# Moving the value path's fourth convolution tap from VectorE to ScalarE plus an accumulating DMA, with the second down-weight load deferred

A Trainium2 kernel in raw Bass, reviewed for correctness before it was run.

## The reference

~~~python
import numpy as np
import jax
import jax.numpy as jnp
def _softmax(x, axis=-1):
    return jax.nn.softmax(x, axis=axis)
def _gelu(x):
    return jax.nn.gelu(x, approximate=True)
def _silu(x):
    return jax.nn.silu(x)
def _sigmoid(x):
    return jax.nn.sigmoid(x)
def _layernorm(x, axis=-1, eps=1e-05):
    m = jnp.mean(x, axis=axis, keepdims=True)
    v = jnp.var(x, axis=axis, keepdims=True)
    return (x - m) / jnp.sqrt(v + eps)
def _scatter_add(tgt, idx, src, axis=0):
    return tgt.at[idx].add(src)
def _segment_sum(src, seg, n):
    return jax.ops.segment_sum(src, seg, n)
kernel_name = 'mk_recurrent_d1_jaxref_r4_53a5fc'
def setup_inputs(seed: int=0):
    np.random.seed(seed)
    _w = jnp.asarray
    def _L0_attn_setup():
        import jax, jax.numpy as jnp
        import numpy as np
        B, S, HID = (2, 512, 512)
        H, D, K = (16, 128, 4)
        ROPE_BASE = 1000000.0
        EPS_NORM = 1e-06
        def _silu(u):
            return u * jax.nn.sigmoid(u)
        def _causal_dwconv(x_bsc, w_ck):
            C, Kw = w_ck.shape
            y = jax.lax.conv_general_dilated(x_bsc.transpose(0, 2, 1), w_ck[:, None, :], (1,), [(Kw - 1, 0)], dimension_numbers=('NCH', 'OIH', 'NCH'), feature_group_count=C)
            return y.transpose(0, 2, 1)
        def _lag(u, s):
            if s == 0:
                return u
            pad = [(0, 0), (s, 0)] + [(0, 0)] * (u.ndim - 2)
            return jnp.pad(u, pad)[:, :u.shape[1]]
        key = jax.random.key(seed)
        ks = jax.random.split(key, 12)
        p = lambda k, shape: jax.random.normal(k, shape, jnp.float32) * 0.02
        x = jax.random.normal(ks[0], (B, S, HID), jnp.float32)
        return {'x': x, 'Wq': p(ks[1], (HID, H * D)), 'Wk': p(ks[2], (HID, H * D)), 'Wv': p(ks[3], (HID, H * D)), 'Wz': p(ks[4], (HID, H * D)), 'Wa': p(ks[5], (HID, H)), 'Wb': p(ks[6], (HID, H)), 'conv_q_w': p(ks[7], (H * D, K)), 'conv_k_w': p(ks[8], (H * D, K)), 'conv_v_w': p(ks[9], (H * D, K)), 'norm_w': jnp.ones((H * D,), jnp.float32), 'Wout': p(ks[10], (H * D, HID))}
    _L0_attn_in = _L0_attn_setup()
    def _L0_ffn_setup():
        import jax, jax.numpy as jnp
        import numpy as np
        @jax.custom_vjp
        def ste_sign(x):
            return jnp.sign(x)
        def _ste_fwd(x):
            return (jnp.sign(x), None)
        def _ste_bwd(_, g):
            return (g,)
        ste_sign.defvjp(_ste_fwd, _ste_bwd)
        D_MODEL = 512
        D_HIDDEN = 2048
        key = jax.random.key(seed)
        k_x, k_up, k_dn = jax.random.split(key, 3)
        x = jax.random.normal(k_x, (2, 512, D_MODEL), dtype=jnp.float32)
        up_weight = jax.random.normal(k_up, (D_HIDDEN, D_MODEL), dtype=jnp.float32) * 0.02
        down_weight = jax.random.normal(k_dn, (D_MODEL, D_HIDDEN), dtype=jnp.float32) * 0.02
        up_scale = jnp.ones((D_HIDDEN,), dtype=jnp.float32)
        down_scale = jnp.ones((D_MODEL,), dtype=jnp.float32)
        output_scale = jnp.ones((1,), dtype=jnp.float32)
        return {'x': x, 'up_weight': up_weight, 'down_weight': down_weight, 'up_scale': up_scale, 'down_scale': down_scale, 'output_scale': output_scale}
    _L0_ffn_in = _L0_ffn_setup()
    _d = {'L0_attn_x': _L0_attn_in['x'], 'L0_attn_Wq': _L0_attn_in['Wq'], 'L0_attn_Wk': _L0_attn_in['Wk'], 'L0_attn_Wv': _L0_attn_in['Wv'], 'L0_attn_Wz': _L0_attn_in['Wz'], 'L0_attn_Wa': _L0_attn_in['Wa'], 'L0_attn_Wb': _L0_attn_in['Wb'], 'L0_attn_conv_q_w': _L0_attn_in['conv_q_w'], 'L0_attn_conv_k_w': _L0_attn_in['conv_k_w'], 'L0_attn_conv_v_w': _L0_attn_in['conv_v_w'], 'L0_attn_norm_w': _L0_attn_in['norm_w'], 'L0_attn_Wout': _L0_attn_in['Wout'], 'L0_ffn_up_weight': _L0_ffn_in['up_weight'], 'L0_ffn_down_weight': _L0_ffn_in['down_weight'], 'L0_ffn_up_scale': _L0_ffn_in['up_scale'], 'L0_ffn_down_scale': _L0_ffn_in['down_scale'], 'L0_ffn_output_scale': _L0_ffn_in['output_scale']}
    _x0 = _d['L0_attn_x']
    _d['L0_attn_x'] = jax.random.normal(jax.random.fold_in(jax.random.key(seed), 1), (1, 2048, 512), dtype=_x0.dtype)
    del _x0
    return _d
def reference(L0_attn_x, L0_attn_Wq, L0_attn_Wk, L0_attn_Wv, L0_attn_Wz, L0_attn_Wa, L0_attn_Wb, L0_attn_conv_q_w, L0_attn_conv_k_w, L0_attn_conv_v_w, L0_attn_norm_w, L0_attn_Wout, L0_ffn_up_weight, L0_ffn_down_weight, L0_ffn_up_scale, L0_ffn_down_scale, L0_ffn_output_scale):
    def _L0_attn_ref(x, Wq, Wk, Wv, Wz, Wa, Wb, conv_q_w, conv_k_w, conv_v_w, norm_w, Wout):
        import jax, jax.numpy as jnp
        import numpy as np
        B, S, HID = (2, 512, 512)
        H, D, K = (16, 128, 4)
        ROPE_BASE = 1000000.0
        EPS_NORM = 1e-06
        def _silu(u):
            return u * jax.nn.sigmoid(u)
        def _causal_dwconv(x_bsc, w_ck):
            C, Kw = w_ck.shape
            y = jax.lax.conv_general_dilated(x_bsc.transpose(0, 2, 1), w_ck[:, None, :], (1,), [(Kw - 1, 0)], dimension_numbers=('NCH', 'OIH', 'NCH'), feature_group_count=C)
            return y.transpose(0, 2, 1)
        def _lag(u, s):
            if s == 0:
                return u
            pad = [(0, 0), (s, 0)] + [(0, 0)] * (u.ndim - 2)
            return jnp.pad(u, pad)[:, :u.shape[1]]
        Bc, Sc, _ = x.shape
        q = _silu(x @ Wq)
        k = _silu(x @ Wk)
        v = _silu(x @ Wv)
        z = x @ Wz
        a = x @ Wa
        b = x @ Wb
        q = _causal_dwconv(q, conv_q_w)
        k = _causal_dwconv(k, conv_k_w)
        v = _causal_dwconv(v, conv_v_w)
        q = q.reshape(Bc, Sc, H, D)
        k = k.reshape(Bc, Sc, H, D)
        v = v.reshape(Bc, Sc, H, D)
        inv = 1.0 / ROPE_BASE ** (jnp.arange(0, D, 2, dtype=jnp.float32) / D)
        fr = jnp.arange(Sc, dtype=jnp.float32)[:, None] * inv[None, :]
        cos = jnp.concatenate([jnp.cos(fr), jnp.cos(fr)], -1)[None, :, None, :]
        sin = jnp.concatenate([jnp.sin(fr), jnp.sin(fr)], -1)[None, :, None, :]
        def rot_half(u):
            u1, u2 = jnp.split(u, 2, axis=-1)
            return jnp.concatenate([-u2, u1], axis=-1)
        q = q * cos + rot_half(q) * sin
        k = k * cos + rot_half(k) * sin
        q = q / jnp.maximum(jnp.linalg.norm(q, axis=-1, keepdims=True), 1e-12)
        k = k / jnp.maximum(jnp.linalg.norm(k, axis=-1, keepdims=True), 1e-12)
        scale = 1.0 / D ** 0.5
        out = jnp.zeros_like(v)
        for s in range(K):
            k_s = _lag(k, s)
            v_s = _lag(v, s)
            a_s = _lag(a, s)
            attn = jnp.einsum('bshd,bshd->bsh', q, k_s) * scale
            gate = jax.nn.sigmoid(a_s * b)
            out = out + (attn * gate)[..., None] * v_s
        out = out.reshape(Bc, Sc, H * D)
        rms = jax.lax.rsqrt(jnp.mean(out * out, axis=-1, keepdims=True) + EPS_NORM)
        out = out * rms * norm_w * _silu(z)
        return out @ Wout
    def _L0_ffn_ref(x, up_weight, down_weight, up_scale, down_scale, output_scale):
        import jax, jax.numpy as jnp
        import numpy as np
        @jax.custom_vjp
        def ste_sign(x):
            return jnp.sign(x)
        def _ste_fwd(x):
            return (jnp.sign(x), None)
        def _ste_bwd(_, g):
            return (g,)
        ste_sign.defvjp(_ste_fwd, _ste_bwd)
        D_MODEL = 512
        D_HIDDEN = 2048
        up_w = ste_sign(up_weight)
        down_w = ste_sign(down_weight)
        hidden = jnp.einsum('bsd,hd->bsh', x, up_w) * up_scale
        hidden = jax.nn.relu(hidden)
        out = jnp.einsum('bsh,dh->bsd', hidden, down_w) * down_scale
        return out * output_scale
    x = L0_attn_x
    xn = _layernorm(x, axis=-1)
    s = _L0_attn_ref(xn, L0_attn_Wq, L0_attn_Wk, L0_attn_Wv, L0_attn_Wz, L0_attn_Wa, L0_attn_Wb, L0_attn_conv_q_w, L0_attn_conv_k_w, L0_attn_conv_v_w, L0_attn_norm_w, L0_attn_Wout)
    g = _silu(_L0_ffn_ref(xn, L0_ffn_up_weight, L0_ffn_down_weight, L0_ffn_up_scale, L0_ffn_down_scale, L0_ffn_output_scale))
    x = x + s * g
    return x
_drawn_inputs = setup_inputs
def setup_inputs(seed=0):
    import zlib
    import numpy as np
    out = dict(_drawn_inputs(seed))
    spreads = {'L0_attn_norm_w': (1.0, 0.2),
     'L0_ffn_up_scale': (1.0, 0.2),
     'L0_ffn_down_scale': (1.0, 0.2)}
    factors = {}
    for name, (base, spread) in spreads.items():
        noise = np.random.default_rng([zlib.crc32(name.encode()), seed]).standard_normal(out[name].shape)
        drawn = base * np.exp(spread * noise) if base else spread * noise
        out[name] = jnp.asarray(drawn.astype(out[name].dtype))
    for name, factor in factors.items():
        out[name] = (out[name] * factor).astype(out[name].dtype)
    return out
~~~

## The kernel before

This version passed the check below.

Parts that the change does not touch are left out, as marked.

~~~python
import concourse.bass as bass
from concourse import mybir
from collections import namedtuple
from contextlib import ExitStack
def gated_recurrent_block_kernel(
    nc: bass.Bass,
    x: bass.AP,
    wq: bass.AP,
    wk: bass.AP,
    wv: bass.AP,
    wz: bass.AP,
    wa: bass.AP,
    wb: bass.AP,
    conv_q: bass.AP,
    conv_k: bass.AP,
    conv_v: bass.AP,
    norm_w: bass.AP,
    wout: bass.AP,
    up_t: bass.AP,
    down_t: bass.AP,
    up_scale: bass.AP,
    down_scale: bass.AP,
# ... lines 23 to 27 left out
):
    fp32 = mybir.dt.float32
    f32r = mybir.dt.float32r
    ALU = mybir.AluOpType
    ACT = mybir.ActivationFunctionType
    P = 128
    S, HID = x.shape
    KT = HID // P
    HD = wq.shape[1]
    D = P
    H = HD // D
    FH = up_t.shape[1]
    FT = FH // P
    CH = 512
    G = S // CH
    BC = CH // P
    NB = S // P
    LAGS = 4
    HALO = LAGS - 1
    TAPS = 4
    BW = P + LAGS
    AB = 2 * H
    LN_EPS, RMS_EPS, NORM_FLOOR = 1e-5, 1e-6, 1e-24
    SCALE = float(D) ** -0.5
    C_ID, C_SEL, C_HALO, C_BAND, C_PER, C_WIN = 0, P, 2 * P, 3 * P, 3 * P + BW, 3 * P + BW + LAGS
    WIN = 2 * LAGS
    o_scratch = nc.dram_tensor("o_scratch", [HD, S], fp32).ap()
    rq_scratch = nc.dram_tensor("rq_scratch", [G, P + LAGS, BC], fp32).ap()
# ... lines 56 to 60 left out
    with top:
        def sb(name, shape, dt=fp32, at=top):
            return at.enter_context(nc.sbuf_tensor(name, shape, dt))
        def sem(name, at=top):
            return at.enter_context(nc.semaphore(name))
# ... lines 66 to 70 left out
        sq_sum = sb("sq_sum", [P, S])
        ones = sb("ones", [P, 2])
        ones_set = sem("ones_set")
        o_stored = [sem(f"o_stored{i}") for i in range(2)]
        o_done, out_sq_done, sq_added = (sem(n) for n in ("o_done", "out_sq_done", "sq_added"))
        nw_sb = sb("nw_sb", [P, H])
        us_sb = sb("us_sb", [P, FT])
        WG = 2
        up_raw = sb("up_raw", [P, 2, KT, WG * P])
        down_raw = sb("down_raw", [P, 2, WG, HID])
        up_in = [sem(f"up_in{i}") for i in range(2)]
        down_in = [sem(f"down_in{i}") for i in range(2)]
        def load_ffn_weights(sp, i):
            sp.dma_start(up_raw[:, i % 2, :, :],
                         up_t.rearrange("(t p) n -> p t n", p=P)[:, :, i * WG * P:(i + 1) * WG * P]
                         ).then_inc(up_in[i % 2], 16)
            sp.dma_start(down_raw[:, i % 2, :, :],
                         down_t.rearrange("(j p) n -> p j n", p=P)[:, i * WG:(i + 1) * WG, :]
                         ).then_inc(down_in[i % 2], 16)
        def sum_squares(bank):
            for b in range(NB):
                last = nc.tensor.matmul(bank[:, 2 * b:2 * b + 2], sq_sum[:, b * P:(b + 1) * P],
                                        ones[:, :], start=True, stop=True)
            return last
        ident = const[:, C_ID:C_ID + P]
        sel_own = const[:, C_SEL:C_SEL + P]
        sel_next = const[:, C_HALO:C_HALO + P]
        band = const[:, C_BAND:C_BAND + BW]
        period = const[:, C_PER:C_PER + LAGS]
        window = const[:, C_WIN:C_WIN + WIN]
        banks = [top.enter_context(nc.psum_tensor(f"bank{i}", [P, 512], fp32)) for i in range(4)]
        pair = top.enter_context(nc.psum_tensor("bank45", [P, 1024], fp32))
        halves = top.enter_context(nc.psum_tensor("bank67", [P, 1024], fp32))
# ... lines 104 to 161 left out
def attention(nc, env):
    (fp32, f32r, ALU, ACT, P, S, HID, KT, H, D, CH, G, BC, NB, LAGS, HALO, TAPS, BW, AB, SCALE, LN_EPS,
     NORM_FLOOR, WIN, WG, sem, wait) = (
        env[n] for n in ("fp32", "f32r", "ALU", "ACT", "P", "S", "HID", "KT", "H", "D", "CH", "G", "BC", "NB",
                         "LAGS", "HALO", "TAPS", "BW", "AB", "SCALE", "LN_EPS", "NORM_FLOOR", "WIN", "WG",
# ... lines 167 to 179 left out
    NC = H * G
    HALF = D // 2
    bank_qv, bank_kz = banks[0], banks[1]
    bank_tqv, bank_tk = banks[2], banks[3]
    HALF_CH = CH // 2
# ... lines 185 to 196 left out
    AHEAD = BC + 1
# ... lines 198 to 207 left out
    HALF_NB = NB // 2
# ... lines 209 to 254 left out
    rq_last_in = sem("rq_last_in")
    rq_masked = sem("rq_masked")
    rq_joined = sem("rq_joined")
    scores_done = sem("scores_done")
    gates_done = sem("gates_done")
    gated = sem("gated")
    coef_done = sem("coef_done")
    out_done = sem("out_done")
    spill_saved = sem("spill_saved")
    out_joined = sem("out_joined")
    z_done = sem("z_done")
    sq_asked = sem("sq_asked")
    def back(h, g, k):
        h2, g2 = (h, g - k) if g >= k else (h - 1, g - k + G)
        if isinstance(h2, int) and not 0 <= h2 < H:
            return None
        return h2, g2
    def schedule(eng, step):
        for h in (0, 1):
            for g in range(G):
                step(h, g)
        with eng.Fori(2, H - 1) as h:
            for g in range(G):
                step(h, g)
        for g in range(G):
            step(H - 1, g)
    def is_start(h, g):
        return isinstance(h, int) and h == 0 and g == 0
    def is_last(h):
        return isinstance(h, int) and h >= H - 1
    def cols(g):
        return slice(g * CH, (g + 1) * CH)
    def on_sync(sp):
        def load_x(g):
            sp.dma_start(xt[g], x_view[:, g * BC:(g + 1) * BC, :]).then_inc(x_in[BC + g - 1], 16)
        x_view = env["x"].rearrange("(b p) d -> p b d", p=P)
        for b in range(BC):
            sp.dma_start(xt[0][:, b, :], x_view[:, b, :]).then_inc(x_in[b], 16)
            if b == 0:
                sp.dma_start(const[:, :], env["masks"]).then_inc(const_in, 16)
        load_x(1)
        wait(sp, ab_zeroed, 1)
        sp.dma_start(ab_raw[:, :, 0:H], env["wa"].rearrange("(t p) n -> p t n", p=P)).then_inc(ab_in, 16)
        sp.dma_start(ab_raw[:, :, H:AB], env["wb"].rearrange("(t p) n -> p t n", p=P)).then_inc(ab_in, 16)
        for n in "qk":
            sp.dma_start(raw[n][:, :, :], w_slice(n, 0)).then_inc(raw_in[n], 16)
# ... lines 301 to 303 left out
        for n in "qkv":
            sp.dma_start(cw[n][:, :], env[f"conv_{n}"]).then_inc(small_in, 16)
        sp.dma_start(nw_sb[:, :], env["norm_w"]).then_inc(small_in, 16)
        sp.dma_start(us_sb[:, :], env["up_scale"]).then_inc(small_in, 16)
        sp.dma_start(cos[:, :], env["rope_cos"]).then_inc(tables_in, 16)
        sp.dma_start(sin[:, :], env["rope_sin"]).then_inc(tables_in, 16)
        wait(sp, abw_lo, 1)
        sp.dma_start(raw["z"][:, :, :], w_slice("z", 0)).then_inc(raw_in["z"], 16)
        wait(sp, turned_x, 2 * BC)
        def store_rq(g1, c):
            wait(sp, root_done, c)
            own = rnorm[:, g1 % 2, 0:BC]
            sp.dma_start(rq_scratch[g1, 0:P, :], own).then_inc(rq_stored, 16)
            sp.dma_start(rq_scratch[g1, P:P + LAGS, 0:BC - 1], own[0:LAGS, 1:BC]).then_inc(rq_stored, 16)
            first = own[0:LAGS, 0:1] if g1 > 0 else rot["q"][0:LAGS, S:S + 1]
            sp.dma_start(rq_scratch[(g1 - 1) % G, P:P + LAGS, BC - 1:BC], first,
# ... lines 320 to 325 left out
        def store_o(h3, g3, k):
            wait(sp, o_done, k + 1)
            sp.dma_start(o_scratch[bass.ds(h3 * D, D), cols(g3)], o_buf[:, g3 % 2, :]
                         ).then_inc(o_stored[g3 % 2], 16)
        def load_weights(n, h):
            wait(sp, wlo_done[n], h)
            sp.dma_start(raw[n][:, :, :], w_slice(n, h)).then_inc(raw_in[n], 16)
        def step(h, g):
            c = h * G + g
            if not is_last(h):
                if g == 0:
                    for n in "qkv":
                        load_weights(n, h + 1)
                if g == 2:
                    load_weights("z", h + 1)
            if at := back(h, g, 1):
                store_rq(at[1], c)
            for n in "qk":
                wait(sp, conv_done[n], 3 * c + 3)
                wait(sp, rope_done[n], 3 * (c - 1))
                for to, frm in ((0, HALF), (HALF, 0)):
                    sp.dma_start(swapped[n][to:to + HALF, g % 2, :], y[n][frm:frm + HALF, g % 2, :]
                                 ).then_inc(swap_in[n][g % 2], 16)
            if at := back(h, g, 2):
                load_rq(at[1], c)
            if at := back(h, g, 3):
                store_o(at[0], at[1], c - 3)
        for i in range(2):
            env["load_ffn_weights"](sp, i)
        sp.wait_ge(cleared, 6)
        schedule(sp, step)
        store_rq(G - 1, NC)
        load_rq(G - 2, NC)
        load_rq(G - 1, NC, rq_last_in)
        store_o(H - 1, G - 3, NC - 3)
        ffn.load_weights(2)
        ffn.load_weights(3)
        store_o(H - 1, G - 2, NC - 2)
        store_o(H - 1, G - 1, NC - 1)
    def on_gpsimd(pool):
        def root_of_variance(b):
            before = len([i for i in by_act if i < b])
            if b in by_act:
                pool.wait_ge(squares_summed, before + 1)
                nc.gpsimd.tensor_scalar(rstd[:, b:b + 1], mean_var[:, b, 1:2], 1.0 / HID, LN_EPS,
                                        ALU.mult, ALU.add).then_inc(var_eps, 1)
            else:
                pool.wait_ge(moments, b + 1 - before)
                nc.gpsimd.tensor_scalar(rstd[:, b:b + 1], mean_var[:, b, 1:2], LN_EPS, None, ALU.add
                                        ).then_inc(var_eps, 1)
            pool.wait_ge(var_eps, b + 1)
            nc.gpsimd.tensor_tensor(rstd[:, b:b + 1], rstd[:, b:b + 1], neg_half[:, b:b + 1], ALU.pow
                                    ).then_inc(rstd_done, 1)
        def mean_from_sum(i):
            mean = mean_var[:, by_act[i], 0:1]
            pool.wait_ge(x_summed, i + 1)
            nc.gpsimd.tensor_scalar(mean, mean, -1.0 / HID, None, ALU.mult).then_inc(minus_mean, 1)
        nc.gpsimd.memset(neg_half[:, :], -0.5).then_inc(root_set, 1)
        nc.gpsimd.memset(ab_raw[:, :, :], 0.0).then_inc(ab_zeroed, 1)
        pool.wait_ge(root_set, 1)
        for b in range(BC):
            root_of_variance(b)
        mean_from_sum(0)
        nc.gpsimd.memset(ones[:, :], 1.0).then_inc(ones_set, 1)
        for n in "qkv":
            nc.gpsimd.memset(u[n][:, 0, 0:HALO], 0.0).then_inc(cleared, 1)
        nc.gpsimd.memset(rot["q"][:, S:S + LAGS], 0.0).then_inc(cleared, 1)
        nc.gpsimd.memset(carry[:, 0, :], 0.0).then_inc(cleared, 1)
        def split_lo(n, h):
            wait(pool, whi_done[n], h + 1)
            nc.gpsimd.tensor_tensor(w_lo[n][:, :, :], raw[n][:, :, :], w_hi[n][:, :, :].bitcast(fp32),
                                    ALU.subtract).then_inc(wlo_done[n], 1)
        for b in range(BC, NB):
# ... lines 399 to 405 left out
            if b in (BC + 1, 2 * BC + 1, 3 * BC + 1):
                split_lo("qkv"[b // BC - 1], 0)
        nc.gpsimd.memset(sq_sum[:, :], 0.0).then_inc(cleared, 1)
        split_lo("z", 0)
        pool.wait_ge(const_in, 16)
        pool.wait_ge(cleared, 6)
        def roots(h1, g1, c):
            wait(pool, norms_done, c)
            pool.sem_inc(norms_seen, 1)
# ... lines 415 to 418 left out
            nc.gpsimd.tensor_tensor(rnorm[:, g1 % 2, :], norms[:, g1 % 2, :],
                                    neg_half[:, 0:2 * BC], ALU.pow).then_inc(root_done, 1)
        def gate_keys(h1, g1, c):
            wait(pool, root_done, c)
            nc.gpsimd.tensor_tensor(
# ... lines 424 to 426 left out
        def make_gates(g2, k):
            win = rq_win[:, g2 % 2, :, :]
            if isinstance(k, int) and k == NC - 1:
                pool.wait_ge(rq_last_in, 16)
            else:
                wait(pool, rq_in, 16 * (k + 1))
            nc.gpsimd.tensor_tensor(win, win, window[:, :, None].broadcast_to([P, WIN, BC]), ALU.mult
                                    ).then_inc(rq_masked, 1)
            wait(pool, rq_masked, k + 1)
            nc.gpsimd.tensor_tensor(rq_own[:, :, :], win[:, 0:LAGS, :], win[:, LAGS:WIN, :], ALU.add
                                    ).then_inc(rq_joined, 1)
            wait(pool, rq_joined, k + 1)
            wait(pool, rnorm_done, k + 1)
            wait(pool, gated, k)
            nc.gpsimd.tensor_tensor(gates[:, :, :], rq_own[:, :, :].rearrange("p r b -> p b r"),
                                    gate_k[:, g2, :, :], ALU.mult).then_inc(gates_done, 1)
        def add_squares(g, k):
            wait(pool, out_sq_done, k + 1)
            pool.sem_inc(sq_asked, 1)
            nc.gpsimd.dma_start(sq_sum[:, cols(g)], out_sq[:, :], accum_op=ALU.add).then_inc(sq_added, 16)
        def step(h, g):
            c = h * G + g
            if at := back(h, g, 1):
                roots(at[0], at[1], c)
                if is_start(h, g - 1):
                    pool.wait_ge(gate_done, 2)
                gate_keys(at[0], at[1], c)
            if at := back(h, g, 2):
                make_gates(at[1], c - 2)
            if at := back(h, g, 4):
                add_squares(at[1], c - 4)
        schedule(pool, step)
        roots(H - 1, G - 1, NC)
        gate_keys(H - 1, G - 1, NC)
        add_squares(0, NC - 4)
# ... lines 462 to 465 left out
    def on_scalar(act):
# ... lines 467 to 485 left out
        for b in range(NB):
            if b == BC:
                act.wait_ge(ab_in, 32)
                nc.scalar.activation(ab_hi[:, :, :], ab_raw[:, :, :], ACT.Copy).then_inc(abw_hi, 1)
            act.wait_ge(turned_x, b + 1)
            nc.scalar.activation(x_hi[:, :, b * P:(b + 1) * P],
                                 turn_banks[b % 4].rearrange("p (t n) -> p t n", t=KT),
                                 ACT.Copy).then_inc(hi_done, 1)
            if b + AHEAD in by_act:
                sum_x(by_act.index(b + AHEAD))
            if b - 1 + AHEAD in by_act:
                sum_squares_of_x(by_act.index(b - 1 + AHEAD))
            if b % 3 == 2 and b // 3 < 3:
                n = "qkv"[b // 3]
                act.wait_ge(raw_in[n], 16)
                nc.scalar.activation(w_hi[n][:, :, :], raw[n][:, :, :], ACT.Copy).then_inc(whi_done[n], 1)
            if b == 2 * BC + 1:
                ab_out(0)
            if b == 3 * BC + 2:
                ab_out(1)
        act.wait_ge(small_in, 16 * 5)
        act.wait_ge(cleared, 6)
        def split_hi(n, h, c):
            wait(act, raw_in[n], 16 * (h + 1))
            wait(act, proj_done[n], c + 1)
            nc.scalar.activation(w_hi[n][:, :, :], raw[n][:, :, :], ACT.Copy).then_inc(whi_done[n], 1)
        def silu_and_tap(n, bank, h, g, c):
            wait(act, proj_done[n], c + 1)
            wait(act, conv_done[n], 3 * (c - 1))
            nc.scalar.activation(u[n][:, g % 2, HALO:], bank[:, :], ACT.Silu).then_inc(silu_done[n], 1)
            wait(act, conv_done[n], 3 * c)
            wait(act, silu_done[n], 2 * c + 1)
            if n == "v":
                wait(act, turned_v, c - 1)
            else:
                wait(act, rope_done[n], 3 * (c - 1))
                wait(act, turned_qk, c - 1)
            if g < G - 1:
                nc.scalar.activation(u[n][:, (g + 1) % 2, 0:HALO], bank[:, CH - HALO:CH], ACT.Silu
                                     ).then_inc(silu_done[n], 1)
            else:
                nc.scalar.activation(u[n][:, 0, 0:HALO], rot["q"][:, S:S + HALO], ACT.Copy
                                     ).then_inc(silu_done[n], 1)
            nc.scalar.activation(y[n][:, g % 2, :], u[n][:, g % 2, 0:CH], ACT.Copy,
                                 scale=cw[n][:, bass.ds(h * TAPS, 1)]).then_inc(tap_done[n], 1)
        silu_and_tap("q", bank_qv, 0, 0, 0)
        silu_and_tap("k", bank_kz, 0, 0, 0)
        ab_out(2)
        ab_out(3)
        act.wait_ge(raw_in["z"], 16)
        nc.scalar.activation(w_hi["z"][:, :, :], raw["z"][:, :, :], ACT.Copy).then_inc(whi_done["z"], 1)
        def copy_v(g1, c):
            wait(act, turned_v, c)
            wait(act, out_done, c - 3)
            nc.scalar.activation(v_tok[:, g1 * BC:(g1 + 1) * BC, :],
                                 bank_tqv[:, :].rearrange("p (b d) -> p b d", b=BC),
                                 ACT.Copy).then_inc(v_tok_done, 1)
        def save_spill(g3, c):
            wait(act, out_done, c - 2)
            wait(act, out_joined, c - 3)
            nc.scalar.activation(carry[:, 2 * g3 + 1:2 * g3 + 3, :], out_spill, ACT.Copy
                                 ).then_inc(spill_saved, 1)
        def square_out(k):
            wait(act, o_done, k + 1)
            wait(act, sq_added, 16 * k)
            nc.scalar.activation(out_sq[:, :].rearrange("p (a n) -> p a n", a=2), out_sums, ACT.Square
                                 ).then_inc(out_sq_done, 1)
        def square_qk(g1, c):
            wait(act, turned_qk, c)
            wait(act, rnorm_done, c - 2)
# ... lines 556 to 561 left out
        def silu_z(g2, k, bank):
            wait(act, proj_done["z"], k + 1)
            wait(act, o_done, k - 1)
            nc.scalar.activation(z_act[:, g2 % 2, :], bank[:, :], ACT.Silu).then_inc(z_done, 1)
        def step(h, g):
# ... lines 567 to 585 left out
            if at := back(h, g, 2):
                silu_z(at[1], c - 2, bank_kz)
            if at := back(h, g, 1):
                copy_v(at[1], c)
            if is_start(h, g - 1):
                for i in range(2):
                    part = gate0[:, i * HALF_NB:(i + 1) * HALF_NB, :]
                    act.wait_ge(prod_done, i + 1)
                    nc.scalar.activation(part, part, ACT.Tanh, scale=0.5).then_inc(tanh_done, 1)
            if at := back(h, g, 3):
                save_spill(at[1], c)
            if g == 1 and not (isinstance(h, int) and h == 0):
                split_hi("z", h, c - 2)
        schedule(act, step)
        square_qk(G - 1, NC)
        square_out(NC - 4)
        silu_z(G - 2, NC - 2, bank_kz)
        copy_v(G - 1, NC)
        save_spill(G - 3, NC)
        silu_z(G - 1, NC - 1, bank_qv)
        ffn.down_signs(0)
        ffn.down_signs(1)
        for n in "qk":
            act.wait_ge(rope_done[n], 3 * NC)
        ffn.hidden(0, 0)
        square_out(NC - 3)
        ffn.hidden(0, 1)
        save_spill(G - 2, NC + 1)
        ffn.hidden(0, 2)
        square_out(NC - 2)
        ffn.hidden(0, 3)
        save_spill(G - 1, NC + 2)
        act.wait_ge(o_done, NC)
        ffn.up_signs(2)
        ffn.down_signs(2)
        square_out(NC - 1)
    def on_vector(dve):
        def moments_of(b):
# ... lines 624 to 642 left out
        for b in range(NB + 4):
            if b == BC:
                normalize(b - 1)
                x_low(0)
            if b < NB and b not in by_act:
                moments_of(b)
            if b != BC and 1 <= b < NB + 1:
                normalize(b - 1)
            if b > BC:
                x_low(b - 4)
        def conv_tap(n, i, h, g, c):
            if i == 1:
                wait(dve, tap_done[n], c + 1)
            else:
                wait(dve, conv_done[n], 3 * c + i - 1)
            nc.vector.scalar_tensor_tensor(
                y[n][:, g % 2, :], u[n][:, g % 2, i:i + CH], cw[n][:, bass.ds(h * TAPS + i, 1)],
                y[n][:, g % 2, :], ALU.mult, ALU.add).then_inc(conv_done[n], 1)
        def join_out(g3, c):
            wait(dve, spill_saved, c - 2)
            nc.vector.tensor_tensor(out_begin, out_begin, carry[:, 2 * g3:2 * g3 + 2, :], ALU.add
                                    ).then_inc(out_joined, 1)
        def split_lo(n, h):
            wait(dve, whi_done[n], h + 1)
            nc.vector.tensor_tensor(w_lo[n][:, :, :], raw[n][:, :, :], w_hi[n][:, :, :].bitcast(fp32),
                                    ALU.subtract).then_inc(wlo_done[n], 1)
        def rope(n, i, g, c):
            to, sw = rot[n][:, cols(g)], swapped[n][:, g % 2, :]
            if i == 0:
                wait(dve, conv_done[n], 3 * c + 3)
                wait(dve, scores_done, c - 3)
                op = nc.vector.tensor_tensor(to, y[n][:, g % 2, :], cos[:, cols(g)], ALU.mult)
            elif i == 1:
                wait(dve, swap_in[n][g % 2], 32 * (c // 2 + 1) if isinstance(c, int) else
                     c * 16 + (32 if g % 2 == 0 else 16))
                op = nc.vector.tensor_tensor(sw, sw, sin[:, cols(g)], ALU.mult)
# ... lines 679 to 696 left out
        def make_o(h3, g3, k):
            wait(dve, out_joined, k + 1)
            wait(dve, z_done, k + 1)
            wait(dve, o_stored[g3 % 2], 16 * (k // 2) if isinstance(k, int) else 8 * k - (8 if g3 % 2 else 0))
            nc.vector.scalar_tensor_tensor(
                o_buf[:, g3 % 2, :].rearrange("p (a n) -> p a n", a=2), out_sums,
                nw_sb[:, bass.ds(h3, 1)], z_act[:, g3 % 2, :].rearrange("p (a n) -> p a n", a=2),
                ALU.mult, ALU.mult).then_inc(o_done, 1)
        def step(h, g):
            c = h * G + g
# ... lines 707 to 723 left out
                        gate0[:, blocks, :].rearrange("p b (h r) -> p b h r", h=H),
                        pick_banks[i].rearrange("p (b h r) -> p b h r", b=HALF_NB, h=H),
                        ab[:, blocks, 0:H][:, :, :, None].broadcast_to([P, HALF_NB, H, LAGS]),
                        ALU.mult).then_inc(prod_done, 1)
            if is_start(h, g):
                dve.wait_ge(tables_in, 32)
            rope("q", 0, g, c)
            rope("k", 0, g, c)
            if g == 3 and not is_last(h):
                split_lo("q", h + 1)
            conv_tap("v", 1, h, g, c)
            conv_tap("v", 2, h, g, c)
            conv_tap("v", 3, h, g, c)
            if g == 3 and not is_last(h):
                split_lo("k", h + 1)
                split_lo("v", h + 1)
            if at := back(h, g, 3):
                join_out(at[1], c)
            for i in (1, 2):
                rope("q", i, g, c)
                rope("k", i, g, c)
            if is_start(h, g - 1):
                for i in range(2):
                    part = gate0[:, i * HALF_NB:(i + 1) * HALF_NB, :]
                    dve.wait_ge(tanh_done, i + 1)
                    nc.vector.tensor_scalar(part, part, 1.0, 0.5 * SCALE, ALU.add, ALU.mult
                                            ).then_inc(gate_done, 1)
            if at := back(h, g, 2):
                gate_scores(at[1], c - 2)
            if at := back(h, g, 3):
                make_o(at[0], at[1], c - 3)
            if g == 1 and not (isinstance(h, int) and h == 0):
                split_lo("z", h)
            if at := back(h, g, 2):
# ... lines 758 to 773 left out
    def on_tensor(pe):
# ... lines 775 to 781 left out
        TERMS = 3 * KT
# ... lines 783 to 818 left out
        for b in range(NB):
# ... lines 820 to 822 left out
            elif b in (BC + 3, BC + 4):
                project_ab(0, early if b == BC + 3 else late)
            elif b in (BC + 5, BC + 6):
                project("k", bank_kz, 0, 0, 0, early if b == BC + 5 else late)
            elif b in (BC + 7, BC + 8):
                project_ab(1, early if b == BC + 7 else late)
            elif b in (BC + 9, BC + 10):
                project_ab(2, early if b == BC + 9 else late)
        project_ab(3)
        pe.wait_ge(cleared, 6)
        def turn_v(g1, c):
            wait(pe, norms_done, c)
            wait(pe, conv_done["v"], 3 * c)
            for b in range(BC):
                last = nc.tensor.transpose(bank_tqv[:, b * P:(b + 1) * P],
                                           y["v"][:, g1 % 2, b * P:(b + 1) * P], ident)
            last.then_inc(turned_v, 1)
        def sum_values(g3, c):
            wait(pe, coef_done, c - 2)
            wait(pe, v_tok_done, c - 2)
            wait(pe, o_done, c - 3)
            wait(pe, out_sq_done, c - 3)
            for b in range(BC):
                at = b % 2 * P
                last = nc.tensor.matmul(two[:, b // 2, at:at + BW], v_tok[:, g3 * BC + b, :],
                                        coef[:, g3 % 2, b, :], start=(b % 2 == 0),
                                        stop=(b % 2 == 1), skip_group_check=True)
            last.then_inc(out_done, 1)
        def turn_qk(g1, c):
            wait(pe, v_tok_done, c - 1)
            wait(pe, norms_done, c - 1)
            for n, bank in (("q", bank_tqv), ("k", bank_tk)):
                wait(pe, conv_done[n], 3 * c)
                for b in range(BC):
                    last = nc.tensor.transpose(bank[:, b * P:(b + 1) * P],
# ... lines 858 to 914 left out
        score(G - 2, NC - 2)
        ffn.up(0, 0)
        pe.wait_ge(z_done, NC - 1)
        ffn.up(0, 1)
        ffn.up(0, 2)
        score(G - 1, NC - 1)
        sum_values(G - 2, NC + 1)
        ffn.up(0, 3)
        sum_values(G - 1, NC + 2)
        pe.wait_ge(z_done, NC)
        pe.wait_ge(v_tok_done, NC)
        pe.wait_ge(gated, NC)
    return on_sync, on_gpsimd, on_scalar, on_vector, on_tensor
def ffn_and_output(nc, env):
    (fp32, f32r, ALU, ACT, P, S, HID, KT, H, D, HD, FT, CH, G, BC, NB, RMS_EPS, sb, sem, wait) = (
        env[n] for n in ("fp32", "f32r", "ALU", "ACT", "P", "S", "HID", "KT", "H", "D", "HD", "FT", "CH", "G",
                         "BC", "NB", "RMS_EPS", "sb", "sem", "wait"))
    sp, pool, act, dve, pe = nc.sync, nc.gpsimd, nc.scalar, nc.vector, nc.tensor
    (neg_half, x_hi, x_lo, us_sb, banks, pair, banks2, o_scratch, WG, up_raw, down_raw, up_in,
     down_in, load_ffn_weights, o_stored, o_done, out_sq_done, sq_added, ones_set) = (
        env[n] for n in ("neg_half", "x_hi", "x_lo", "us_sb", "banks", "pair", "banks2",
                         "o_scratch", "WG", "up_raw", "down_raw", "up_in", "down_in", "load_ffn_weights",
                         "o_stored", "o_done", "out_sq_done", "sq_added", "ones_set"))
    g_scratch = nc.dram_tensor("g_scratch", [S, HID], fp32).ap().rearrange("(b p) d -> p b d", p=P)
    x_view = env["x"].rearrange("(b p) d -> p b d", p=P)
    out_view = env["out"].rearrange("(b p) d -> p b d", p=P)
    WR = 4
    HS = 4
    SQ_AT = 10
    gap_f = sb("gap_f", [P, 24])
    up_sign_a = sb("up_sign_a", [P, 2, KT, WG * P], f32r)
    down_sign_a = sb("down_sign_a", [P, 2, WG, HID], f32r)
    hid_hi = sb("hid_hi", [P, HS, CH], f32r)
    hid_lo = sb("hid_lo", [P, HS, CH], f32r)
# ... lines 949 to 953 left out
    gap_s = sb("gap_s", [P, 2 * CH - HID - 1 - 2 * NB])
    up_sign_b = sb("up_sign_b", [P, FT // WG - 2, KT, WG * P], f32r)
    down_sign_b = sb("down_sign_b", [P, FT // WG - 2, WG, HID], f32r)
    g_buf = sb("g_buf", [P, BC, HID])
# ... lines 958 to 1001 left out
    def is_first(n):
        return isinstance(n, int) and n == 0
    def up_bank(n, j):
        return (up_first if is_first(n) else banks2)[j % 2]
    def acc_of(n):
        return acc_first if is_first(n) else acc
    wout_at = {2 + 3 * t: t for t in range(KT)}
    def out_chunks(eng, chunk):
        second, first = acc_sets[1], acc_sets[0]
        chunk(0, first, None)
        with eng.Fori(0, G // 2 - 1) as m:
            chunk(2 * m + 1, second, first)
            chunk(2 * m + 2, first, second)
        chunk(G - 1, second, first)
    def load_weights(i):
        wait(sp, up_signed, i - 1)
        wait(sp, down_signed, i - 1)
        load_ffn_weights(sp, i)
    def up_signs(i):
        act.wait_ge(up_in[i % 2], 16 * (i // 2 + 1))
        nc.scalar.activation(up_group(i), up_raw[:, i % 2, :, :],
                             ACT.Sign).then_inc(up_signed, 1)
    def down_signs(i):
        act.wait_ge(down_in[i % 2], 16 * (i // 2 + 1))
        nc.scalar.activation(down_group(i), down_raw[:, i % 2, :, :],
                             ACT.Sign).then_inc(down_signed, 1)
    def wout_hi(a, t):
        nc.scalar.activation(wo_tile(x_hi, a, t), wo_raw[:, t, :], ACT.Copy).then_inc(wo_hi_done, 1)
    def hidden(n, j, wout=None):
        i = n * FT + j
        if wout is not None:
            wait(act, wo_in[wout], 16 * n)
        wait(act, up_done, i + 1)
        wait(act, hid_lo_done, i - 1)
        nc.scalar.activation(relu[:, j % 2, :], up_bank(n, j), ACT.Relu,
                             scale=us_sb[:, j:j + 1]).then_inc(relu_done, 1)
        wait(act, relu_done, i + 1)
        wait(act, down_done, i - HS + 1)
        nc.scalar.activation(hid_hi[:, j % HS, :], relu[:, j % 2, :], ACT.Copy).then_inc(hid_hi_done, 1)
        if wout is not None:
            wout_hi(n - 1, wout)
# ... lines 1043 to 1049 left out
    def up(n, j):
        i = n * FT + j
        if is_first(n):
            wait(pe, up_signed, j // WG + 1)
        wait(pe, relu_done, i - 1)
        for k in range(2 * KT):
# ... lines 1056 to 1060 left out
    def down(n, j):
        if is_first(n):
            wait(pe, down_signed, j // WG + 1)
        wait(pe, hid_lo_done, n * FT + j + 1)
        for b in range(BC):
# ... lines 1066 to 1072 left out
    def on_sync(sp):
# ... lines 1074 to 1081 left out
        def store_g(n):
            wait(sp, g_done, (n + 1) * BC)
            sp.dma_start(g_scratch[:, bass.ds(n * BC, BC), :], g_buf[:, :, :]).then_inc(g_stored, 16)
        def store_y(n):
            for b in range(BC):
# ... lines 1087 to 1089 left out
        def out_chunk(n):
            for h in range(H):
# ... lines 1092 to 1099 left out
                if h == H // 2 + 4:
                    if is_first(n):
                        wait(sp, up_signed, FT // WG)
                        wait(sp, down_signed, FT // WG)
                        wait(sp, g_stored, 16 * G)
                    sp.dma_start(x_res, x_view[:, bass.ds(n * BC, BC), :]).then_inc(x_res_in, 16)
                    sp.dma_start(g_res, g_scratch[:, bass.ds(n * BC, BC), :]).then_inc(g_res_in, 16)
        sp.dma_start(scale_row[:, :], env["down_scale"].partition_broadcast(P)).then_inc(scale_in, 16)
        sp.dma_start(out_scale[:, :], env["output_scale"].partition_broadcast(P)).then_inc(scale_in, 16)
        for i in range(4, FT // WG):
            load_weights(i)
        sp.wait_ge(sq_added, 16 * H * G)
        for i in range(2):
            sp.wait_ge(o_stored[i], 16 * (H * G) // 2)
        load_wout(0)
        for h in range(WR):
# ... lines 1116 to 1124 left out
    def on_gpsimd(pool):
        pool.wait_ge(mean_done, 1)
        nc.gpsimd.tensor_tensor(rms[:, :], mean_sq[:, :], neg_half[:, 0:NB], ALU.pow).then_inc(rms_done, 1)
        for b in range(BC - 1):
            pool.wait_ge(acc_read, (2 * G - 1) * BC + b + 1)
            nc.gpsimd.tensor_tensor(y_out[:, b, :], y_out[:, b, :], x_res[:, b, :], ALU.add
                                    ).then_inc(y_done, 1)
    def on_scalar(act):
# ... lines 1133 to 1136 left out
        def out_chunk(n):
            for h in range(H):
# ... lines 1139 to 1145 left out
                else:
                    wait(act, proj_used, n * H + h - HS + 1)
                nc.scalar.activation(o_hi[:, h % HS, :], o_raw[:, h % WR, :], ACT.Copy).then_inc(o_hi_done, 1)
                if is_first(n) and 1 <= h <= BC:
                    silu_g(G - 1, [h - 1])
# ... lines 1151 to 1161 left out
    def on_vector(dve):
# ... lines 1163 to 1210 left out
        for j in range(HS, FT):
# ... lines 1212 to 1216 left out
            if j == SQ_AT + 1:
                dve.wait_ge(sq_total, 1)
                nc.vector.tensor_scalar(
                    mean_sq[:, :], bank_sq[:, 0:2 * NB].rearrange("p (b r) -> p b r", r=2)[:, :, 0],
                    1.0 / HD, RMS_EPS, ALU.mult, ALU.add).then_inc(mean_done, 1)
        dve.wait_ge(scaled, 1)
        def ffn_chunk(n):
# ... lines 1224 to 1235 left out
    def on_tensor(pe):
# ... lines 1237 to 1269 left out
        for j in range(FT):
            if j + 1 >= HS:
                if j + 1 < FT:
                    up(0, j + 1)
                else:
                    pe.wait_ge(out_sq_done, H * G)
                    up(1, 0)
            down(0, j)
            if j == SQ_AT:
                pe.wait_ge(ones_set, 1)
                pe.wait_ge(out_sq_done, H * G)
                pe.wait_ge(sq_added, 16 * H * G)
                env["sum_squares"](bank_sq).then_inc(sq_total, 1)
        pe.wait_ge(mean_done, 1)
        with pe.Fori(1, G - 1) as n:
# ... lines 1285 to 1310 left out
def kernel(**inputs):
# ... lines 1312 to 1337 left out
    for name, a in arrays.items():
        a = np.ascontiguousarray(a)
        feed[f"in_{name}"] = a
        args[name] = nc.dram_tensor(f"in_{name}", a.shape, mybir.dt.from_np(a.dtype), kind="ExternalInput").ap()
    args["out"] = nc.dram_tensor("out_y", (seq, hid), mybir.dt.float32, kind="ExternalOutput").ap()
# ... lines 1343 to 1346 left out
~~~

## The change

The change takes one of the nine per-chunk convolution taps off VectorE, the busiest engine in the attention loop. ScalarE forms the last tap of `v` as a scaled copy of `u["v"]` in `last_tap`, and a GpSimd-queue DMA with `accum_op=ALU.add` adds it into `y["v"]` after VectorE's two taps. The scratch borrows `down_raw[:, 1]`, so the load of that down-weight half moves to after the attention loop, and its sign pass, already in ScalarE's tail, moves behind `hidden(0, 0)`. The final chunk keeps the tap on VectorE, which avoids a DMA wait at the tail.

~~~diff
--- before.py
+++ after.py
@@ -79,12 +79,13 @@
         up_raw = sb("up_raw", [P, 2, KT, WG * P])
         down_raw = sb("down_raw", [P, 2, WG, HID])
         up_in = [sem(f"up_in{i}") for i in range(2)]
         down_in = [sem(f"down_in{i}") for i in range(2)]
-        def load_ffn_weights(sp, i):
+        def load_up(sp, i):
             sp.dma_start(up_raw[:, i % 2, :, :],
                          up_t.rearrange("(t p) n -> p t n", p=P)[:, :, i * WG * P:(i + 1) * WG * P]
                          ).then_inc(up_in[i % 2], 16)
+        def load_down(sp, i):
             sp.dma_start(down_raw[:, i % 2, :, :],
                          down_t.rearrange("(j p) n -> p j n", p=P)[:, i * WG:(i + 1) * WG, :]
                          ).then_inc(down_in[i % 2], 16)
         def sum_squares(bank):
@@ -263,8 +264,13 @@
     spill_saved = sem("spill_saved")
     out_joined = sem("out_joined")
     z_done = sem("z_done")
     sq_asked = sem("sq_asked")
+    DVE_TAPS = {"q": 3, "k": 3, "v": 2}
+    last_tap = down_raw[:, 1, :, :]
+    last_tap_made = sem("last_tap_made")
+    last_tap_asked = sem("last_tap_asked")
+    last_tap_added = sem("last_tap_added")
     def back(h, g, k):
         h2, g2 = (h, g - k) if g >= k else (h - 1, g - k + G)
         if isinstance(h2, int) and not 0 <= h2 < H:
             return None
@@ -279,8 +285,10 @@
         for g in range(G):
             step(H - 1, g)
     def is_start(h, g):
         return isinstance(h, int) and h == 0 and g == 0
+    def is_end(h, g):
+        return is_last(h) and g == G - 1
     def is_last(h):
         return isinstance(h, int) and h >= H - 1
     def cols(g):
         return slice(g * CH, (g + 1) * CH)
@@ -350,11 +358,14 @@
                 load_rq(at[1], c)
             if at := back(h, g, 3):
                 store_o(at[0], at[1], c - 3)
         for i in range(2):
-            env["load_ffn_weights"](sp, i)
+            env["load_up"](sp, i)
+        env["load_down"](sp, 0)
         sp.wait_ge(cleared, 6)
         schedule(sp, step)
+        sp.wait_ge(last_tap_added, 16 * (NC - 1))
+        env["load_down"](sp, 1)
         store_rq(G - 1, NC)
         load_rq(G - 2, NC)
         load_rq(G - 1, NC, rq_last_in)
         store_o(H - 1, G - 3, NC - 3)
@@ -443,10 +454,18 @@
         def add_squares(g, k):
             wait(pool, out_sq_done, k + 1)
             pool.sem_inc(sq_asked, 1)
             nc.gpsimd.dma_start(sq_sum[:, cols(g)], out_sq[:, :], accum_op=ALU.add).then_inc(sq_added, 16)
+        def add_last_tap(g1, c):
+            wait(pool, last_tap_made, c)
+            wait(pool, conv_done["v"], 2 * c)
+            pool.sem_inc(last_tap_asked, 1)
+            nc.gpsimd.dma_start(y["v"][:, g1 % 2, :], last_tap[:, g1 % 2, :], accum_op=ALU.add
+                                ).then_inc(last_tap_added, 16)
         def step(h, g):
             c = h * G + g
+            if at := back(h, g, 1):
+                add_last_tap(at[1], c)
             if at := back(h, g, 1):
                 roots(at[0], at[1], c)
                 if is_start(h, g - 1):
                     pool.wait_ge(gate_done, 2)
@@ -510,13 +529,14 @@
             wait(act, proj_done[n], c + 1)
             nc.scalar.activation(w_hi[n][:, :, :], raw[n][:, :, :], ACT.Copy).then_inc(whi_done[n], 1)
         def silu_and_tap(n, bank, h, g, c):
             wait(act, proj_done[n], c + 1)
-            wait(act, conv_done[n], 3 * (c - 1))
+            wait(act, conv_done[n], DVE_TAPS[n] * (c - 1))
             nc.scalar.activation(u[n][:, g % 2, HALO:], bank[:, :], ACT.Silu).then_inc(silu_done[n], 1)
-            wait(act, conv_done[n], 3 * c)
+            wait(act, conv_done[n], DVE_TAPS[n] * c)
             wait(act, silu_done[n], 2 * c + 1)
             if n == "v":
+                wait(act, last_tap_added, 16 * (c - 1))
                 wait(act, turned_v, c - 1)
             else:
                 wait(act, rope_done[n], 3 * (c - 1))
                 wait(act, turned_qk, c - 1)
@@ -527,8 +547,12 @@
                 nc.scalar.activation(u[n][:, 0, 0:HALO], rot["q"][:, S:S + HALO], ACT.Copy
                                      ).then_inc(silu_done[n], 1)
             nc.scalar.activation(y[n][:, g % 2, :], u[n][:, g % 2, 0:CH], ACT.Copy,
                                  scale=cw[n][:, bass.ds(h * TAPS, 1)]).then_inc(tap_done[n], 1)
+            if n == "v" and not is_end(h, g):
+                nc.scalar.activation(last_tap[:, g % 2, :], u["v"][:, g % 2, HALO:], ACT.Copy,
+                                     scale=cw["v"][:, bass.ds(h * TAPS + HALO, 1)]
+                                     ).then_inc(last_tap_made, 1)
         silu_and_tap("q", bank_qv, 0, 0, 0)
         silu_and_tap("k", bank_kz, 0, 0, 0)
         ab_out(2)
         ab_out(3)
@@ -603,12 +627,12 @@
         copy_v(G - 1, NC)
         save_spill(G - 3, NC)
         silu_z(G - 1, NC - 1, bank_qv)
         ffn.down_signs(0)
-        ffn.down_signs(1)
         for n in "qk":
             act.wait_ge(rope_done[n], 3 * NC)
         ffn.hidden(0, 0)
+        ffn.down_signs(1)
         square_out(NC - 3)
         ffn.hidden(0, 1)
         save_spill(G - 2, NC + 1)
         ffn.hidden(0, 2)
@@ -653,9 +677,9 @@
         def conv_tap(n, i, h, g, c):
             if i == 1:
                 wait(dve, tap_done[n], c + 1)
             else:
-                wait(dve, conv_done[n], 3 * c + i - 1)
+                wait(dve, conv_done[n], DVE_TAPS[n] * c + i - 1)
             nc.vector.scalar_tensor_tensor(
                 y[n][:, g % 2, :], u[n][:, g % 2, i:i + CH], cw[n][:, bass.ds(h * TAPS + i, 1)],
                 y[n][:, g % 2, :], ALU.mult, ALU.add).then_inc(conv_done[n], 1)
         def join_out(g3, c):
@@ -732,9 +756,10 @@
             if g == 3 and not is_last(h):
                 split_lo("q", h + 1)
             conv_tap("v", 1, h, g, c)
             conv_tap("v", 2, h, g, c)
-            conv_tap("v", 3, h, g, c)
+            if is_end(h, g):
+                conv_tap("v", 3, h, g, c)
             if g == 3 and not is_last(h):
                 split_lo("k", h + 1)
                 split_lo("v", h + 1)
             if at := back(h, g, 3):
@@ -831,9 +856,12 @@
         project_ab(3)
         pe.wait_ge(cleared, 6)
         def turn_v(g1, c):
             wait(pe, norms_done, c)
-            wait(pe, conv_done["v"], 3 * c)
+            if isinstance(c, int) and c == NC:
+                pe.wait_ge(conv_done["v"], 2 * NC + 1)
+            else:
+                wait(pe, last_tap_added, 16 * c)
             for b in range(BC):
                 last = nc.tensor.transpose(bank_tqv[:, b * P:(b + 1) * P],
                                            y["v"][:, g1 % 2, b * P:(b + 1) * P], ident)
             last.then_inc(turned_v, 1)
@@ -930,11 +958,11 @@
         env[n] for n in ("fp32", "f32r", "ALU", "ACT", "P", "S", "HID", "KT", "H", "D", "HD", "FT", "CH", "G",
                          "BC", "NB", "RMS_EPS", "sb", "sem", "wait"))
     sp, pool, act, dve, pe = nc.sync, nc.gpsimd, nc.scalar, nc.vector, nc.tensor
     (neg_half, x_hi, x_lo, us_sb, banks, pair, banks2, o_scratch, WG, up_raw, down_raw, up_in,
-     down_in, load_ffn_weights, o_stored, o_done, out_sq_done, sq_added, ones_set) = (
+     down_in, load_up, load_down, o_stored, o_done, out_sq_done, sq_added, ones_set) = (
         env[n] for n in ("neg_half", "x_hi", "x_lo", "us_sb", "banks", "pair", "banks2",
-                         "o_scratch", "WG", "up_raw", "down_raw", "up_in", "down_in", "load_ffn_weights",
+                         "o_scratch", "WG", "up_raw", "down_raw", "up_in", "down_in", "load_up", "load_down",
                          "o_stored", "o_done", "out_sq_done", "sq_added", "ones_set"))
     g_scratch = nc.dram_tensor("g_scratch", [S, HID], fp32).ap().rearrange("(b p) d -> p b d", p=P)
     x_view = env["x"].rearrange("(b p) d -> p b d", p=P)
     out_view = env["out"].rearrange("(b p) d -> p b d", p=P)
@@ -1015,9 +1043,10 @@
         chunk(G - 1, second, first)
     def load_weights(i):
         wait(sp, up_signed, i - 1)
         wait(sp, down_signed, i - 1)
-        load_ffn_weights(sp, i)
+        load_up(sp, i)
+        load_down(sp, i)
     def up_signs(i):
         act.wait_ge(up_in[i % 2], 16 * (i // 2 + 1))
         nc.scalar.activation(up_group(i), up_raw[:, i % 2, :, :],
                              ACT.Sign).then_inc(up_signed, 1)
~~~

## The check

The check is the build for the chip, then a run in the instruction-level simulator with its race detector on. The run must end, and the outputs must be finite and agree with the reference within bounds. The ways it can end:

A. it passes
B. a data race: two accesses to the same memory (SBUF, PSUM or DRAM) that nothing orders, a PSUM bank conflict among them
C. a semaphore race: a wait that different increments can meet, or an increment or clear that is not ordered with a wait and can change what the wait sees
D. deadlock or hang: instructions wait on each other for ever, whether the build finds the cycle, the simulator stops, or the run times out
E. NaN or inf turns up in an output or on the way
F. wrong values: finite, but they differ from the reference by more than the check allows
G. a read of memory that was never written or still holds another tile's data, or an access out of bounds
H. the build refuses the kernel: no space, an operand or instruction that the hardware rules do not allow, or a check of the builder such as low-precision accumulation
I. the chip stops the program with an error

## The review, before the run

Here NC = 64. "Chunk c" means the chunk projected in step c, and helpers called through `back(h, g, 1)` with argument c handle chunk c-1.

**Tap arithmetic.** `u["v"][:, g % 2, HALO:]` is columns 3 to 514, and the scale column `h * TAPS + HALO` is tap 3. This matches the old `conv_tap("v", 3, ...)`. `last_tap` is [128, 2, 512] fp32, so the slices fit. At most the rounding could differ. Safe.

**Counts.** `conv_done["v"]` rises by 2 per chunk and by 3 in the last, to 129. `turn_v` at NC waits for `2 * NC + 1` = 129. The last `conv_tap` waits for 2·63+2 = 128. `last_tap_made` reaches 63, and `last_tap_added` reaches 16·63 = 1008, which is the wait on sync. Safe.

**ScalarE buffers.** The new read of `u["v"]` follows `wait(act, silu_done[n], 2 * c + 1)`. Before that half is rewritten two chunks later, ScalarE has waited for its own intervening Silu, so the read has finished. `y["v"]` and `last_tap` are rewritten after `last_tap_added` 16(c-1) and, for `y`, `turned_v` c-1. This is sound only if those counts mean what they say.

**Borrowed memory.** `load_down(1)` waits for the full total of 1008, so every add has finished. `down_in[1]` then gets loads 1 and 3, with `down_signed` between them. Safe.

**Deadlock.** `add_last_tap` comes first in the Pool step, ahead of the `gate_done` wait. That matters at c = 1, where `gate_done` depends on `copy_v`, `turn_v` and this add. At the tail, `down_signs(1)` needs `load_down(1)`, which needs nothing from ScalarE's tail. `load_weights(3)` now waits behind `hidden(0, 0)`, but `make_o(NC-1)` needs only store NC-3, issued earlier. No cycle found.

**The single semaphore `last_tap_added`.** This place deserves the least trust. The buffers have two halves, but one counter serves both. The intermediate waits are `wait(pe, last_tap_added, 16 * c)` and `wait(act, last_tap_added, 16 * (c - 1))`.

The question is whether the add of chunk c can be issued while the add of chunk c-1 is in flight. Before issuing it, Pool waits for `last_tap_made` c+1 and `conv_done["v"]` 2(c+1). The ScalarE work behind those waits itself waits for `last_tap_added` 16(c-1) and `turned_v` c-1. Those cover chunks up to c-2, not c-1.

The rest of Pool's step does not close the gap. `norms_done` c comes before `turn_v(c)`, because `turn_v` itself waits for it. `rq_in`, `gated` and `out_sq_done` concern older chunks. Pool never waits for `last_tap_added`.

With c = 10, the adds of chunks 9 and 10 can both be open. PE's wait for 160 could then be met by 144 + 12 + 4, with four engines of chunk 9 still outstanding. The Trainium skill's DMA page says that two DMAs in flight on one semaphore can fill an intermediate count between them, advises one semaphore per in-flight slot, and says that one queue does not order completions.

The rest of the kernel avoids this. `swap_in` and `o_stored` are split by parity, and `rq_last_in` exists because two tail loads run together. `sq_added` is serial because `square_out` waits for 16·k before the next add can be asked for.

One thing could rescue it: PE issuing `turn_v(c)` before the `v` projection of chunk c. `proj_done["v"]` c+1 would then imply 16c. That order is in lines not shown. ScalarE runs `copy_v(c)` after `silu_z`, and no `v` Silu appears after it. This suggests that PE projects `v` and `z` first and turns `v` later, leaving the adds unordered. Simulated timing would probably still give correct numbers, but a race detector judges the ordering.

**Other.** Three more semaphores are added, and the accumulating-DMA form is already used by `add_squares`. No uninitialised read was found.

Chances: A 31%, B 9%, C 51%, D 3%, E 0.5%, F 2%, G 1%, H 2%, I 0.5%.

Forecast: C.

## The result

The version failed with a semaphore race.

~~~text
SemaphoreRace: Pool (I-887) increments semaphore 234:last_tap_added from 32 to 48 and is not ordered after PE (I-4654)'s wait for it >= 32, which can be met by Pool (I-869) (incremented it to 32) and also by this update: on hardware the wait may pass after either.
~~~

## The repair

A later version passed the same check. Against the failing version:

~~~diff
--- before.py
+++ after.py
@@ -452,18 +452,19 @@
             nc.gpsimd.tensor_tensor(gates[:, :, :], rq_own[:, :, :].rearrange("p r b -> p b r"),
                                     gate_k[:, g2, :, :], ALU.mult).then_inc(gates_done, 1)
         def add_squares(g, k):
             wait(pool, out_sq_done, k + 1)
             pool.sem_inc(sq_asked, 1)
             nc.gpsimd.dma_start(sq_sum[:, cols(g)], out_sq[:, :], accum_op=ALU.add).then_inc(sq_added, 16)
         def add_last_tap(g1, c):
             wait(pool, last_tap_made, c)
             wait(pool, conv_done["v"], 2 * c)
+            wait(pool, turned_v, c - 1)
             pool.sem_inc(last_tap_asked, 1)
             nc.gpsimd.dma_start(y["v"][:, g1 % 2, :], last_tap[:, g1 % 2, :], accum_op=ALU.add
                                 ).then_inc(last_tap_added, 16)
         def step(h, g):
             c = h * G + g
             if at := back(h, g, 1):
                 add_last_tap(at[1], c)
             if at := back(h, g, 1):
                 roots(at[0], at[1], c)
~~~

## Why

**The fault.** One counter, `last_tap_added`, serves every accumulating DMA that adds the fourth tap into `y["v"]`. Two of these DMAs can be in flight while an engine waits for a count between them. The lines are:

- in `add_last_tap`: `wait(pool, last_tap_made, c)`, `wait(pool, conv_done["v"], 2 * c)` and `.then_inc(last_tap_added, 16)`;
- in `turn_v`: `wait(pe, last_tap_added, 16 * c)`.

**Counting to the message.** `schedule` unrolls h = 0. `back(0, 0, 1)` gives `None`, so step (0, 0) issues no add. Steps (0, 1), (0, 2) and (0, 3) call `add_last_tap` with c = 1, 2 and 3. These raise the counter 0→16, 16→32 and 32→48. Only this DMA increments it, so I-869 is the c = 2 add and I-887 is the c = 3 add. On PE only `turn_v` waits on this counter, and 16·c = 32 means c = 2.

**What orders the third add.**

- It needs `last_tap_made` 3 and `conv_done["v"]` 6.
- The third `last_tap` comes from `silu_and_tap("v", ...)` with c = 2. That waits for `last_tap_added` 16·1 = 16 and `turned_v` 1.
- These cover the first add and the first `turn_v`. Neither says that the second add has landed or that PE has passed its wait for 32.
- Pool issues the second add and goes on. Nothing in its step waits for that add to complete.

The second and third adds can therefore both be open while PE waits for 32. The count can be reached as 16 + 12 + 4, with four engines of the second add still to finish. The checker says this as "can be met by Pool (I-869) (incremented it to 32) and also by this update".

**Not only PE.** `wait(act, last_tap_added, 16 * (c - 1))` in `silu_and_tap` has the same weakness. At its call c, the adds with arguments c-1 and c can both be open. The tool printed only the PE pair. The `sp.wait_ge(last_tap_added, 16 * (NC - 1))` on the sync engine is sound, because it asks for the full total.

**The repair.** Its one line is `wait(pool, turned_v, c - 1)`, placed before the DMA is issued. For c = 3 it asks for `turned_v` 2. The transposes behind that increment follow PE's wait for 32 in PE's program order. The third add therefore cannot start until that wait has passed.

The argument holds for every c by induction. When add c is issued, PE has passed its wait for 16(c-1), and no later add could have helped to fill that count. All c-1 earlier adds have then landed in full, so at most one add is in flight. The ScalarE wait becomes exact by the same serial order. This is a cure, because it removes the overlap that made the count ambiguous.

The new wait closes no cycle. `turn_v` with argument c-1 needs the add with argument c-1, and Pool issues that add one step before the add that now waits. The repaired version passed the check.

**What has nothing to do with it.** `pool.sem_inc(last_tap_asked, 1)`, the split into `load_up` and `load_down`, the moved `ffn.down_signs(1)`, `DVE_TAPS` and the loan of `down_raw[:, 1, :, :]` stand unchanged in the passing version.

**Not settled.** PE's step is left out above. The message shows that nothing in it ordered the second `turn_v` before the third add. The failing run does not show whether any value came out wrong. What the extra wait costs in time is not shown. A semaphore per parity, as `swap_in` and `o_stored` have, might also have served (not run).

## On a chip

It could do harm: PE could transpose `y["v"]` while some partitions still lack the fourth tap, giving finite wrong values with no error. This rests on the Trainium skill's page "DMA: Bandwidth & Descriptors", which says that a later DMA's early engine completions can fill an earlier one's count and reports stale partitions seen that way on trn2. This kernel was not run on a chip, and how often the two adds would overlap there is not shown.

## The review in hindsight

The forecast was right, and so was the cause. The deciding step was to ask what Pool must have seen before it issues the next add. The review traced `last_tap_made` and `conv_done["v"]` back to ScalarE's `wait(act, last_tap_added, 16 * (c - 1))` and `turned_v` c-1, and found that they "cover chunks up to c-2, not c-1". It then checked that the rest of Pool's step does not close the gap, since `norms_done` comes before `turn_v`.

Its example, 160 met by 144 + 12 + 4, is the tool's case at a later trip; the tool reported it at 32. It listed the ScalarE wait as the other intermediate wait on the counter, and it contrasted the counter with `sq_added`, which is serial.

The one open point was a possible rescue through PE's order in lines left out. It judged that from ScalarE's visible order and marked it as uncertain. The run confirmed that no such ordering exists.

## What to carry to other kernels

When several DMAs increment one semaphore, find for each intermediate wait what stops the next DMA from being issued before that wait has passed or the DMAs that it counts have landed in full. Trace the issuer's own waits back and count which earlier DMA they really cover; being one short is enough to fail. Double-buffered data does not make a single counter safe. Possible cures are to make the issuer wait for a sign that the consumer passed its wait, as this repair does, or to give each slot in flight its own semaphore, as the Trainium skill's DMA page advises. In both cases check every engine that waits on the count, and check what holds back the next DMA on the same semaphore until those waits can no longer be met early.
